# A change to a kernel

A Trainium2 kernel in raw Bass. Each change is traced through the code before it is run; then its result is given, and at the end why.

## The inputs

From the reference program:

~~~python
kernel_name = 'mk_early_fusion_d2_tok_img256_r4_0d98c2'
~~~

The reference program's inputs, by name, type and shape:

~~~text
x: float32 [4, 64, 56, 56]
txt: float32 [4, 32, 64]
L0_tok_W1: float32 [576, 64]
L0_tok_b1: float32 [64]
L0_tok_W2: float32 [64, 576]
L0_tok_b2: float32 [576]
L0_tok_W3: float32 [576, 64]
L0_tok_b3: float32 [64]
L0_attn_edge_index: int32 [2, 16384]
L0_attn_Wq: float32 [64, 64]
L0_attn_bq: float32 [64]
L0_attn_Wk: float32 [64, 64]
L0_attn_bk: float32 [64]
L0_attn_Wv: float32 [64, 64]
L0_attn_bv: float32 [64]
L0_attn_Wo: float32 [64, 64]
L0_attn_bo: float32 [64]
L0_attn_gamma: float32 [64]
L0_attn_beta: float32 [64]
L0_ffn_gate_w: float32 [64, 16]
L0_ffn_gate_b: float32 [16]
L0_ffn_w1: float32 [16, 64, 128]
L0_ffn_b1: float32 [16, 128]
L0_ffn_w2: float32 [16, 128, 64]
L0_ffn_b2: float32 [16, 64]
L0_ffn_gamma: float32 [64]
L0_ffn_beta: float32 [64]
L1_attn_Wq: float32 [64, 64]
L1_attn_Wk: float32 [64, 64]
L1_attn_Wv: float32 [64, 64]
L1_ffn_gate_w: float32 [64, 8]
L1_ffn_gate_b: float32 [8]
L1_ffn_W1: float32 [8, 64, 128]
L1_ffn_b1: float32 [8, 128]
L1_ffn_W2: float32 [8, 128, 64]
L1_ffn_b2: float32 [8, 64]
~~~

## The kernel

This version passes the check below. Parts that the changes do not touch are left out, as marked.

~~~python
from contextlib import ExitStack
import concourse.bass as bass
from concourse import mybir
F32 = mybir.dt.float32
F32R = mybir.dt.float32r
BF16 = mybir.dt.bfloat16
F16 = mybir.dt.float16
I32 = mybir.dt.int32
ALU = mybir.AluOpType
ACT = mybir.ActivationFunctionType
X = mybir.AxisListType.X
P = 128
BANK = 512
START = 1
MASKED = -1.0e30
LN_EPS = 1e-5
STAGE = 5
class Chain:
    def __init__(self, eng, sem, done=0, turn=None, per=0):
        self.eng, self.sem, self.done, self.turn, self.per, self.n = eng, sem, done, turn, per, 0
    def mark(self, ins):
        ins.then_inc(self.sem, 1)
        self.n += 1
        return ins
    def value(self):
        return self.done + self.n if self.turn is None else self.turn * self.per + (self.done + self.n)
    def wait(self):
        self.eng.wait_ge(self.sem, self.value())
    def link(self, ins):
        self.mark(ins)
        self.wait()
    def close(self):
        assert self.turn is None or self.n == self.per, (self.n, self.per)
        return self.n
def build(nc, I, out):
    B, C, IH, IW = I["x"].shape
    TXT = I["txt"].shape[1]
    D = C
    IMG = IH * IW
    N = IMG + TXT
    TPB = -(-N // P)
    LAST = N - (TPB - 1) * P
    NPAD = TPB * P
    T = B * TPB
# ... lines 45 to 54 left out
    E0, _, F = I["L0_ffn_w1"].shape
# ... lines 56 to 75 left out
    with ExitStack() as ctx:
        def sb(name, shape, dt=F32, stack=ctx):
            return stack.enter_context(nc.sbuf_tensor(name, shape, dt))
        def sem(name):
            return ctx.enter_context(nc.semaphore(name))
        bank = [ctx.enter_context(nc.psum_tensor(f"bank{i}", [P, BANK], F32)) for i in range(8)]
        H = sb("H", [P, T, D])
# ... lines 83 to 88 left out
        gb = sb("gb", [P, 4, D])
# ... lines 90 to 97 left out
        row_bias = sb("row_bias", [P, 2, D])
# ... lines 99 to 104 stand in the diff
        ln_var = sem("ln_var")
        ln_std = sem("ln_std")
# ... lines 107 to 157 left out
        def weights_sync(e):
            def load(dst, src, **kw):
                e.dma_start(dst, src, **kw).then_inc(w_loaded, 16)
# ... lines 161 to 213 left out
        def weights_gpsimd(e):
# ... lines 215 to 221 left out
            for b in range(B):
                e.memset(H[:, (b + 1) * TPB - 1, :], 0.0).then_inc(w_zeroed, 1)
# ... lines 224 to 248 left out
            e.tensor_tensor(WS[D:P, :], WF[D:P, :], WS[D:P, :].bitcast(F32), ALU.subtract).then_inc(w_rounded, 1)
# ... lines 250 to 273 left out
        def weights_vector(e):
# ... lines 275 to 290 left out
            for t in range(TPC):
                e.wait_ge(hot_used, HOTS + E_PER)
                e.tensor_scalar(mask0[:, t, :], bank[t][:, :], 0.5, MASKED, ALU.is_lt,
                                ALU.mult).then_inc(mask_thresholded, 1)
# ... lines 295 to 431 left out
        def tok_vector(e):
# ... lines 433 to 435 left out
            with e.Fori(0, TURNS) as i:
                def split(c):
# ... lines 438 to 442 left out
                    e.tensor_tensor(h1_lo[c % 2][:, :], h1[c % 2][:, :], hi[:, :].bitcast(F32),
                                    ALU.subtract).then_inc(t_split, 1)
# ... lines 445 to 455 left out
                for c in range(UC):
# ... lines 457 to 460 left out
                    for g in range(G5):
                        e.wait_ge(t_gate, i * (UC * G5) + (c * G5 + g + 1 + 4))
                        e.tensor_tensor(gated[c % 2][:, g, :].rearrange("p (h w) -> p h w", w=IW),
                                        gate[(c * G5 + g) % NG][:, :].rearrange("p (h w) -> p h w", w=IW),
                                        taps(g, u, j), ALU.mult).then_inc(t_gated, 1)
# ... lines 466 to 468 left out
                for u in range(UB):
                    for k in range(0, TPB, TPC):
                        r = u * TGROUPS + k // TPC
                        e.wait_ge(t_turned, i * (UB * TGROUPS) + (r + 1 + START))
                        whole = k + TPC < TPB
                        n, hi = (TPC, P) if whole else (1, IMG % P)
                        e.tensor_copy(H[0:hi, bass.ds(i * (UB * TPB) + (u * TPB + k), n), :],
                                      bank[2 + r % 2][0:hi, :].rearrange("p (t c) -> p t c", c=P)[:, 0:n, 0:D]
                                      ).then_inc(t_inH, 1)
        ctx_t.close()
        ctx_i.close()
# ... lines 480 to 540 stand in the diff
        def turner(name, stack, banks, chunks):
            CHUNKS_TURNED[0] += chunks
            return {"dup": [sb(f"{name}_dup{j}", [P, TPC, 2, D], F32, stack) for j in range(DUPS)],
                    "banks": banks, "before": CHUNKS_TURNED[0] - chunks, **t_sems}
        def turned_by(tr, done, n):
            return done + (tr["before"] + n)
        def double_chunk(e, tr, done, k, tokens, n):
            e.wait_ge(tr["turned"], turned_by(tr, done, max(k + 1 - DUPS, 0)))
            e.activation(tr["dup"][k % DUPS][:, 0:n, :, :], tokens.unsqueeze(2).broadcast_to([P, n, 2, D]),
# ... lines 550 to 561 left out
        def low_chunk(e, tr, done, k, n, hi, lo):
            e.wait_ge(tr["high"], turned_by(tr, done, k + 1))
            e.tensor_tensor(lo, tr["banks"][k % len(tr["banks"])][:, 0:n * P], hi.bitcast(F32),
                            ALU.subtract).then_inc(tr["low"], 1)
# ... lines 566 to 573 left out
        def ffn(name, E, w2, kind, into, k, C0, N0, P0, L0, norms):
# ... lines 575 to 580 left out
            LG = sb(f"{name}_LG", [P, T, E], F32, st)
            WH = sb(f"{name}_WH", [P, T, E], F32R, st)
# ... lines 583 to 662 left out
            def b_vector(e):
# ... lines 664 to 667 left out
                if kind == "gelu":
                    ch.link(e.tensor_reduce(top, L, X, ALU.max))
                    e.tensor_tensor(L, L, over_e(top), ALU.subtract).then_inc(g_exp, 1)
# ... lines 671 to 687 left out
                else:
                    e.tensor_tensor(ex, red[:, 3, :], top, ALU.subtract).then_inc(g_exp, 1)
# ... lines 690 to 711 left out
            def c_gpsimd(e):
# ... lines 713 to 715 left out
                def widen(c, par, fresh):
# ... lines 717 to 719 left out
                    for g in range(4):
                        src = (WH[:, :, :].bitcast(F32), LG[:, :, :])[g % 2]
                        a = e.tensor_copy(v[:, g, :, 0:E], tiles(src, c))
                    a.then_inc(ext_ready, 1)
                def beta(c):
                    h = tiles(H, c)
                    e.tensor_tensor(h, h, gb[:, 3, :].unsqueeze(1).broadcast_to([P, TPC, D]), ALU.add).then_inc(G["n_beta"], 1)
                widen(0, 0, True)
                def body(c, par, past, last):
                    if not last:
                        widen(c + 1, 1 - par, not past)
                    for p in range(1, PAIRS_E):
                        e.wait_ge(weighted, c * PAIRS_E + (P0 + p + 1))
                        e.wait_ge(summed, c * ADDS + (P0 - C0 + p - 1))
                        e.tensor_tensor(total[par][:, :], total[par][:, :], term[p % TR][:, :], ALU.add).then_inc(summed, 1)
                        if p == 2 and norms:
                            beta(c)
                loop_chunks(e, body)
            def c_tensor(e):
# ... lines 739 to 783 left out
                def body(c, par, past, last):
                    for x in range(E):
                        if x == min(4, E // 2 - 1) and past:
                            turn_out(c - 1, 1 - par)
                        if x == E - 7 and not last:
                            turn_tokens(c + 1)
                        if x == E - 3 and not last:
                            turn_weights(c + 1, 1 - par)
                        if x % 2 == 1 and x + 1 < E:
                            spread(c, par, x // 2 + 1)
                        elif x % 2 == 1 and not last:
                            spread(c + 1, 1 - par, 0)
                        if x + 2 < E:
                            hidden(c, par, x + 2)
                        elif not last:
                            hidden(c + 1, 1 - par, x + 2 - E)
                        output(c, x)
# ... lines 801 to 812 left out
            def norm_step(e, c, w, step):
                y, src = tiles(Y, c), tiles((Y, H)[w], c)
# ... lines 815 to 821 left out
                elif step == 2:
                    ch.link(e.tensor_tensor(csq[:, :, :], y, y, ALU.mult))
                    ch.link(e.tensor_reduce(s[:, 2, :], csq[:, :, :], X, ALU.add))
                    e.tensor_scalar(s[:, 3, :], s[:, 2, :], 1.0 / D, LN_EPS, ALU.mult, ALU.add).then_inc(G[f"n{w}_var"], 1)
# ... lines 826 to 833 left out
            def deviation(e, c, w):
                e.wait_ge(G[f"n{w}_var"], c + 1)
                e.activation(cs[w][:, 3, :], cs[w][:, 3, :], ACT.Sqrt).then_inc(G[f"n{w}_std"], 1)
            def c_scalar(e):
# ... lines 838 to 856 left out
                def body(c, par, past, last):
                    for x in range(E):
                        n = c * E + x
                        e.wait_ge(h_ready, n + (N0 + 1))
                        if not isinstance(n, int) or n >= RING:
                            e.wait_ge(used, n + (N0 - RING + 1))
                        e.activation(hid[x % RING][:, :], bank[x % 2][:, :], func,
                                     bias=bcol(name + "_b1", x)).then_inc(act_done, 1)
                        if x % 2 == 0 and x >= 2 and not copier_is_vector:
                            copy_spread(e, c, x // 2)
                        if x == 0 and not copier_is_vector and past:
                            copy_spread(e, c, 0)
                        if norms and past == 2 and x == 7:
                            deviation(e, c - 2, 1)
                        if norms and past and x == 13:
                            deviation(e, c - 1, 0)
                        if x == E - 8 and not last:
                            double(c + 1)
                        if x == E - 6 and not last:
                            high(c + 1, 1 - par)
                        if x == E - 2 and not last:
                            weights_in(c + 1, 1 - par)
# ... lines 879 to 882 left out
            def c_vector(e):
                def add_out(c):
                    e.wait_ge(y_turned, c + (C0 + 1))
                    both = bank[7][:, :].rearrange("p (t a d) -> p t a d", a=2, d=D)
                    e.tensor_tensor(tiles(into, c), tiles(into, c), both[:, :, 0, :], ALU.add).then_inc(y_half, 1)
                    e.wait_ge(y_half, c + (C0 + 1))
                    e.tensor_tensor(tiles(into, c), tiles(into, c), both[:, :, 1, :], ALU.add).then_inc(y_added, 1)
                    e.wait_ge(y_added, c + (C0 + 1))
                def low(c, par):
                    e.wait_ge(x_high, c + (C0 + 1))
                    e.tensor_tensor(XL[par][:, :], bank[6][:, :], XH[par][:, :].bitcast(F32),
                                    ALU.subtract).then_inc(x_low, 1)
# ... lines 895 to 897 left out
                def body(c, par, past, last):
                    for p in range(PAIRS_E):
                        m = c * PAIRS_E + p
                        if p == PAIRS_E - 3 and not last:
                            low(c + 1, 1 - par)
                        e.wait_ge(used, c * E + (N0 + 2 * p + 2))
                        e.wait_ge(wb_copied, m + (P0 + 1))
                        if p == 0:
                            if not isinstance(c, int) or c >= 2:
                                e.wait_ge(y_turned, c + (C0 - 1))
                            dst = total[par]
                        else:
                            dst = term[p % TR]
                            if p >= TR:
                                e.wait_ge(summed, c * ADDS + (P0 - C0 + p - TR))
                            elif past:
                                e.wait_ge(summed, c * ADDS + (P0 - C0))
                        e.scalar_tensor_tensor(out=dst[:, :], in0=bank[4 + p % 2][:, :], scalar=bcol(name + "_b2", p),
                                               in1=wb[p % 2][:, :], op0=ALU.add, op1=ALU.mult).then_inc(weighted, 1)
                        if copier_is_vector and not (last and p == PAIRS_E - 1):
                            copy_spread(e, c, p + 1)
                        if norms and past == 2:
                            for step in SECOND_NORM_AT[p]:
                                norm_step(e, c - 2, 1, step)
                        if p == min(2, PAIRS_E // 2 - 1) and past:
                            add_out(c - 1)
                        if norms and past:
                            for step in FIRST_NORM_AT[p]:
                                norm_step(e, c - 1, 0, step)
# ... lines 927 to 952 left out
        VS = {n: sem("v0_" + n) for n in "v_ready v_biased v_high v_low o_ready o_biased o_turned o_added".split()}
# ... lines 954 to 956 left out
        def later_tensor(e):
            with e.Fori(0, B // VB) as i:
                for u in range(VT + 3):
# ... lines 960 to 975 left out
                    if u >= 3:
                        s = u - 3
                        e.wait_ge(VS["o_biased"], i * VT + (s + 1 + START))
                        e.wait_ge(VS["o_added"], i * VT + max(s - 1, 0) + START)
# ... lines 980 to 982 left out
        def later_scalar(e):
# ... lines 984 to 1004 left out
        def later_vector(e):
            with e.Fori(0, B // VB) as i:
                for u in range(VT + 3):
# ... lines 1008 to 1010 left out
                    if 1 <= u <= VT:
# ... lines 1012 to 1017 left out
                        e.tensor_tensor(vVL[s % 2][:, 0:w], af[s % 2][:, 0:w], vVH[s % 2][:, 0:w].bitcast(F32),
                                        ALU.subtract).then_inc(VS["v_low"], 1)
                    if u >= 3:
# ... lines 1021 to 1023 left out
                        e.tensor_tensor(tokens, tokens, bank[6 + s % 2][:, :].rearrange("p (t c) -> p t c", c=P)[:, 0:n, 0:D],
                                        ALU.add).then_inc(VS["o_added"], 1)
        ctx_a = ExitStack()
# ... lines 1027 to 1034 left out
        ql = sb("a0_ql", [P, BANK], F32R, ctx_a)
        ks = sb("a0_ks", [P, BANK], F32R, ctx_a)
        kh = [sb(f"a0_kh{j}", [P, BANK], F32R, ctx_a) for j in range(2)]
        vx = sb("a0_vx", [P, TPC, HEADS, 32], F32, ctx_a)
        PR = 3
        prob = [sb(f"a0_prob{j}", [P, BANK], F32, ctx_a) for j in range(PR)]
        probT = [sb(f"a0_probT{j}", [P, TPC, BANK], F32, ctx_a) for j in range(2)]
        nmax = sb("a0_nmax", [P, TPC * HEADS], F32, ctx_a)
        oT = sb("a0_oT", [P, 2, BANK], F32, ctx_a)
# ... lines 1044 to 1061 stand in the diff
                    product(e, bank[2 + j][:, :], W("a0_" + name), AH[:, 0:BANK], AL[:, 0:BANK]).then_inc(A["qkv_ready"], 1)
                e.wait_ge(A["v_biased"], i + (1 + START))
# ... lines 1064 to 1090 left out
                e.wait_ge(A["w_added"], i + START)
# ... lines 1092 to 1121 left out
                e.wait_ge(A["w_biased"], i + (1 + START))
# ... lines 1123 to 1130 stand in the diff
                e.wait_ge(A["qkv_ready"], i * 3 + (2 + START))
# ... lines 1132 to 1134 left out
                for n in range(TILES + 1):
                    if n < TILES:
                        e.wait_ge(A["max_ready"], i * TILES + (n + 1 + START))
                        e.wait_ge(A["p_turned"], i * TILES + max(n - PR + 1, 0) + START)
                        e.activation(prob[n % PR][:, :], bank[n % 3][:, :], ACT.Exp,
# ... lines 1140 to 1145 stand in the diff
                e.wait_ge(A["att_turned"], i * TPC + (TPC + START))
# ... lines 1147 to 1152 stand in the diff
            e.wait_ge(A["p_turned"], i * TILES + (n + 1 + START))
            dst = probT[h % 2][:, :, t * P:(t + 1) * P]
            src = bank[3 + n % 3][:, :].rearrange("p (k q) -> p k q", k=TPC)
            if done == "p_copied_a":
                e.activation(dst, src, ACT.Copy).then_inc(A[done], 1)
# ... lines 1158 to 1164 stand in the diff
                e.wait_ge(A["q_biased"], i + (1 + START))
                e.tensor_copy(qh[:, :], qf[:, :]).then_inc(A["q_high"], 1)
                e.wait_ge(A["q_high"], i + (1 + START))
                e.tensor_tensor(ql[:, :], qf[:, :], qh[:, :].bitcast(F32), ALU.subtract).then_inc(A["q_low"], 1)
# ... lines 1169 to 1171 left out
                e.tensor_tensor(ks[D:P, :], kf[D:P, :], ks[D:P, :].bitcast(F32), ALU.subtract).then_inc(A["k_low"], 1)
# ... lines 1173 to 1177 left out
                for n in range(TILES + 1):
                    h = n // TPC
                    if n < TILES:
                        if n % TPC == 0:
                            e.wait_ge(A["s_ready"], i * TILES + max((h - 1) * TPC, 0) + START)
                            e.tensor_scalar(kh[h % 2][:, :], ks[:, :].bitcast(F32), head_rows[:, h:h + 1], None,
                                            ALU.mult).then_inc(A["kh_ready"], 1)
                        e.wait_ge(A["s_ready"], i * TILES + (n + 1 + START))
# ... lines 1186 to 1191 stand in the diff
                    e.reciprocal(rsum[:, t, :], o[:, :, DH]).then_inc(A["r_ready"], 1)
                    e.wait_ge(A["r_ready"], i * TPC + (t + 1 + START))
                    e.wait_ge(A["att_turned"], i * TPC + max(t - 1, 0) + START)
                    for m in range(2):
                        a = e.tensor_tensor(att[t % 2][:, m, :].rearrange("p (h d) -> p h d", d=DH), o[:, :, 0:DH],
                                            rsum[:, t, :].unsqueeze(2).broadcast_to([P, HEADS, DH]), ALU.mult)
                    a.then_inc(A["att_ready"], 1)
                e.wait_ge(A["att_high"], i + (1 + START))
                e.tensor_tensor(AL[:, 0:BANK], bank[2][:, :], AH[:, 0:BANK].bitcast(F32), ALU.subtract).then_inc(A["att_low"], 1)
                e.wait_ge(A["w_turned"], i + (1 + START))
# ... lines 1202 to 1207 stand in the diff
        hotk = [sb(f"far_hotk{j}", [P, NPAD], BF16, ctx_f) for j in range(2)]
# ... lines 1209 to 1229 left out
        ctx_f.close()
# ... lines 1231 to 1233 left out
        FS = dict(zip(f_names.split(), A.values()))
        SLOTS = E_PER + 1
        JOBS = NS + 1
# ... lines 1237 to 1242 stand in the diff
            for n in t_sems:
                e.sem_inc(t_sems[n], B * NS)
        def far_tensor(e):
            e.sem_inc(FS["hot_used"], 2)
            with e.Fori(0, TPB) as q:
                with e.Fori(0, E_PER // 2) as j:
# ... lines 1249 to 1304 left out
        def far_scalar(e):
            with e.Fori(0, TPB) as q:
                with e.Fori(0, B) as b:
# ... lines 1308 to 1316 left out
                    with e.Fori(0, HEADS) as h:
# ... lines 1318 to 1322 left out
                        for k, (c, w) in enumerate(SPANS):
                            e.wait_ge(FS["p_turned"], u * NS + (k + 1 + START))
# ... lines 1325 to 1330 stand in the diff
            s.mark(e.tensor_copy(eq[:, :], edges_f[:, 0, :]))
            for k, (c, w) in enumerate(SPANS):
                s.mark(e.tensor_scalar(ekr[:, k, :], edges_f[:, 1, :], float(-c), None, ALU.add))
# ... lines 1334 to 1336 left out
            with e.Fori(0, TPB) as q:
# ... lines 1338 to 1359 left out
                e.tensor_scalar(selfk[:, :], selfk[:, :], float(P), None, ALU.add).then_inc(FS["mask_ready"], 1)
                with e.Fori(0, B) as b:
# ... lines 1362 to 1387 left out
                    with e.Fori(0, HEADS) as h:
# ... lines 1389 to 1398 left out
                        e.tensor_reduce(f_nm[:, NS:NS + 1], f_nm[:, 0:NS], X, ALU.min).then_inc(FS["max_ready"], 1)
# ... lines 1400 to 1407 left out
                    e.tensor_tensor(f_al[:, :], bank[0][:, 0:P], f_ah[:, :].bitcast(F32), ALU.subtract).then_inc(FS["att_low"], 1)
                    e.wait_ge(FS["out_ready"], r + (1 + START))
                    o = far_out[:, bass.ds(b * TPB + q, 1), :].rearrange("p t d -> p (t d)")
                    y = Y[:, bass.ds(b * TPB + q, 1), :].rearrange("p t d -> p (t d)")
                    s.link(e.tensor_tensor(o, y, bank[1][:, 0:D], ALU.add))
                    s.link(e.tensor_tensor(o, o, row_bias[:, 1, :], ALU.add))
                    s.close()
                    e.sem_inc(FS["unit_done"], 1)
            for b in range(B):
# ... lines 1417 to 1422 stand in the diff
                stage(e)
        def near_or_far(e, near, far_):
            beyond = e.value_load(any_far[0:1, 0:1])
            with e.If(beyond <= 0):
                near(e)
            with e.If(beyond > 0):
                far_(e)
        f0 = ffn("f0", E0, f0_w2, "relu", Y, 0, 0, 0, 0, 0, True)
        ctx_b = ExitStack()
# ... lines 1432 to 1437 left out
        vf1 = [sb(f"a1_vf{j}", [P, BANK], F32, ctx_b) for j in range(2)]
        V = sb("a1_V", [P, TPB, D], F32, ctx_b)
        PB = 2
        pT = [sb(f"a1_pT{j}", [P, NS, BANK], F32, ctx_b) for j in range(PB)]
        vs = [sb(f"a1_vs{j}", [P, NS, D], F32, ctx_b) for j in range(2)]
        oS = sb("a1_oS", [P, 4, BANK], F32, ctx_b)
        nm = [sb(f"a1_nm{j}", [P, NS], F32, ctx_b) for j in range(2)]
        sm = [sb(f"a1_sm{j}", [P, NS], F32, ctx_b) for j in range(2)]
        fc = [sb(f"a1_fc{j}", [P, NS], F32, ctx_b) for j in range(2)]
# ... lines 1447 to 1452 stand in the diff
                   "max_ready exp_ready min_ready f_ready dve scaled pv_done o_ready o_copied o_turned o_added")
        Z = {n: sem("a1_" + n) for n in b_names.split()}
# ... lines 1455 to 1461 left out
        for j in range(TPB):
            first_chunk.append(at_chunk)
            at_chunk += len(widths(j))
# ... lines 1465 to 1470 stand in the diff
            e.memset(laterf[:, :], 0.0).then_inc(Z["set"], 1)
# ... lines 1472 to 1480 left out
            with e.Fori(0, B) as i:
                for j in range(TPB):
# ... lines 1483 to 1485 left out
                    e.tensor_tensor(vs[j % 2][:, 0:nc_, :], V[:, j, :].unsqueeze(1).broadcast_to([P, nc_, D]),
                                    fc[j % 2][:, 0:nc_].unsqueeze(2).broadcast_to([P, nc_, D]),
# ... lines 1488 to 1494 stand in the diff
                    e.wait_ge(b_tr["low"], turned_by(b_tr, i * NS, k + 1))
# ... lines 1496 to 1501 left out
                def values(k):
                    e.wait_ge(Z["v_stored"], i * NS + max(k - 1, 0) + START)
                    e.wait_ge(Z["v_copied"], i * NS + (k + 1 + START))
                    for t in range(SPANS[k][1] // P):
                        mm = e.transpose(bank[5 + k % 2][:, t * P:(t + 1) * P], vf1[k % 2][:, t * P:(t + 1) * P], ident[:, :])
                    mm.then_inc(Z["v_turned"], 1)
# ... lines 1508 to 1550 left out
                for q in range(4):
                    e.wait_ge(Z["o_added"], i * 4 + max(q - 1, 0) + START)
                    e.wait_ge(Z["o_copied"], i * 4 + (q + 1 + START))
                    for t in range(TPC if q < 3 else 1):
# ... lines 1555 to 1562 stand in the diff
                    n = w // P
                    double_chunk(e, b_tr, i * NS, k, Y[:, bass.ds(i * TPB + k * TPC, n), :], n)
# ... lines 1565 to 1578 left out
                for j in range(TPB):
                    for c, w in enumerate(widths(j)):
# ... lines 1581 to 1585 left out
                            if c == 0:
                                e.wait_ge(Z["dve"], i * (TPB * SMALL) + (j - 1) * SMALL + START)
# ... lines 1588 to 1593 stand in the diff
                    e.activation(fc[j % 2][:, 0:nc_], nm[j % 2][:, 0:nc_], ACT.Exp, bias=tot[j % 2][:, 0:1],
                                 scale=-1.0).then_inc(Z["f_ready"], 1)
                for q in range(4):
                    e.wait_ge(Z["pv_done"], i * CHUNKS + (CHUNKS + START))
                    if q < 3:
                        a = e.activation(oS[:, q, :], bank[4 + q][:, :], ACT.Copy)
# ... lines 1600 to 1608 stand in the diff
                    hi = P if k < NS - 1 else LAST
                    e.tensor_copy(V[0:hi, k * TPC:k * TPC + n, :],
                                  bank[5 + k % 2][0:hi, :].rearrange("p (t c) -> p t c", c=P)[:, 0:n, 0:D]
                                  ).then_inc(Z["v_stored"], 1)
                low_chunk(e, b_tr, i * NS, 0, SPANS[0][1] // P, QH[:, 0:BANK], QL[:, 0:BANK])
                for k, (c, w) in enumerate(SPANS):
                    if k + 1 < NS:
                        c2, w2 = SPANS[k + 1]
# ... lines 1617 to 1623 left out
                    e.tensor_tensor(QL[:, c:c + w], qf1[k % 2][:, 0:w], QH[:, c:c + w].bitcast(F32),
                                    ALU.subtract).then_inc(Z["q_low"], 1)
                    e.wait_ge(Z["k_high"], i * NS + (k + 1 + START))
                    e.tensor_tensor(KS[D:P, c:c + w], kf1[k % 2][D:P, 0:w], KS[D:P, c:c + w].bitcast(F32),
                                    ALU.subtract).then_inc(Z["k_low"], 1)
# ... lines 1629 to 1631 left out
                def tile_sums(j):
                    nc_ = len(widths(j))
                    r = j % 2
                    ch = Chain(e, Z["dve"], START + j * SMALL, i, TPB * SMALL)
                    e.wait_ge(Z["f_ready"], i * TPB + (j + 1 + START))
                    ch.link(e.tensor_tensor(sm[r][:, 0:nc_], sm[r][:, 0:nc_], fc[r][:, 0:nc_], ALU.mult))
                    ch.link(e.tensor_reduce(tot[r][:, 1:2], sm[r][:, 0:nc_], X, ALU.add))
# ... lines 1639 to 1644 stand in the diff
                        src = bank[n % RS][:, 0:w]
                        e.wait_ge(Z["s_ready"], i * CHUNKS + (n + 1 + START))
                        if j == 0:
                            src = pT[0][:, c, 0:w]
                            e.wait_ge(Z["pv_done"], i * CHUNKS + START)
                            if c == 0:
                                a = e.tensor_tensor(src, bank[n % RS][:, 0:w], laterf[:, 0:w], ALU.add)
                            else:
                                a = e.tensor_scalar(src, bank[n % RS][:, 0:w], first_key[:, :], None, ALU.add)
                            a.then_inc(Z["masked"], 1)
                            e.wait_ge(Z["masked"], i * NS + (n + 1 + START))
                        e.tensor_reduce(nm[j % 2][:, c:c + 1], src, X, ALU.max, negate=True).then_inc(Z["max_ready"], 1)
# ... lines 1657 to 1659 left out
                    e.tensor_reduce(tot[j % 2][:, 0:1], nm[j % 2][:, 0:len(ws)], X, ALU.min).then_inc(Z["min_ready"], 1)
                tile_sums(TPB - 1)
                for q in range(4):
                    e.wait_ge(Z["o_turned"], i * 4 + (q + 1 + START))
                    if q < 3:
                        h = H[:, bass.ds(i * TPB + 2 * q * TPC, 2 * TPC), :].rearrange("p (a t) d -> p t a d", a=2)
                        o = bank[q % 2][:, :].rearrange("p (t a d) -> p t a d", a=2, d=D)
                        e.tensor_tensor(h, h, o, ALU.add).then_inc(Z["o_added"], 1)
# ... lines 1668 to 1693 stand in the diff
                if st[which] is not None:
# ... lines 1695 to 1697 left out
        def _(e):
            run(e, 0)
            for b in range(B):
                e.dma_start(out[b, 0:(TPB - 1) * P, :].rearrange("(t p) d -> p t d", p=P),
                            H[:, b * TPB:(b + 1) * TPB - 1, :]).then_inc(stored, 16)
                e.dma_start(out[b, (TPB - 1) * P:N, :], H[0:LAST, (b + 1) * TPB - 1, :]).then_inc(stored, 16)
            e.wait_ge(stored, 2 * B * 16)
        @block.gpsimd
        def _(e):
            run(e, 1)
        @block.scalar
        def _(e):
            run(e, 2)
        @block.vector
        def _(e):
            run(e, 3)
        @block.tensor
        def _(e):
# ... lines 1716 to 1722 left out
def kernel(**inputs):
# ... lines 1724 to 1729 left out
    for name in _INS:
        a = _np.ascontiguousarray(inputs[name])
        arrays[f"in_{name}_dram"] = a
        ins[name] = nc.dram_tensor(f"in_{name}_dram", a.shape, _mybir.dt.from_np(a.dtype), kind="ExternalInput").ap()
# ... lines 1734 to 1739 left out
~~~

## The check

Each version is built for the chip and then run in the instruction-level simulator with its race detector on. The run must end, and the outputs must be finite and agree with the reference within bounds. A version can fail by a data race, a semaphore race, a deadlock, NaN or inf, wrong values, a read of memory that it has not written, or a refusal by the build. The simulator fills memory that was never written with NaN and refuses most reads of bytes that still belong to an earlier tile. The race detector takes semaphore waits and drains, with what follows from them, as order. Queue order serves between TensorE's matmuls and transposes, except in the row-tile case below; on another engine it does not order a compute instruction's write after an earlier compute instruction's read, whatever the distance. It also counts as data races, when nothing orders them, two engines on one PSUM bank and 32-partition quadrant, reads included; two matmuls from different row tiles of one tiling mode into one bank and quadrant; and two Pool instructions in which different Q7 cores both read or both write the same 16 partitions, the cores being counted from each operand's start partition. A wait on an engine's compute instruction covers its earlier compute instructions. Most reads of SBUF or PSUM bytes last written under another tensor's name are refused, padding included.

## Change 1, to the kernel above

~~~diff
--- before.py
+++ after.py
@@ -99,6 +99,8 @@
         any_far = sb("any_far", [1, 1], I32)
         stage_done = sem("stage_done")
         stored = sem("stored")
+        norm_sems = [{n: sem(f"norm{j}_{n}") for n in ("dve", "var", "std")} for j in range(2)]
+        beta_in = sem("beta_in")
         ln_dve = sem("ln_dve")
         ln_centred = sem("ln_centred")
         ln_squared = sem("ln_squared")
@@ -480,61 +482,75 @@
         assert TPB % TPC == 1
         Y = sb("Y", [P, T, D])
         stat = sb("stat", [P, 4, T])
-        NORMS = 4
-        LN_LINKS = B + 1 + B + 1
+        ctx_n = ExitStack()
+        squares = [sb(f"squares{j}", [P, TPB, D], F32, ctx_n) for j in range(2)]
+        ctx_n.close()
         def rows_of(t, b):
-            return t[:, b * TPB:(b + 1) * TPB, :]
-        def over_d(t2, b):
-            return t2[:, b * TPB:(b + 1) * TPB].unsqueeze(2).broadcast_to([P, TPB, D])
-        def over_t(v):
-            return v.unsqueeze(1).broadcast_to([P, TPB, D])
-        def norm_vector(e, k, src, affine=None):
-            ch = Chain(e, ln_dve, k * LN_LINKS)
+            return t[:, b * TPB:(b + 1) * TPB, :] if isinstance(b, int) else t[:, bass.ds(b * TPB, TPB), :]
+        def over_d(t2, n=TPB):
+            return t2.unsqueeze(2).broadcast_to([P, n, D])
+        def over_t(v, n=TPB):
+            return v.unsqueeze(1).broadcast_to([P, n, D])
+        def of_entry(t2, b):
+            return t2[:, b * TPB:(b + 1) * TPB]
+        def norm_vector(e):
+            ch = Chain(e, ln_dve)
             for b in range(B):
-                ch.mark(e.tensor_reduce(stat[:, 0, b * TPB:(b + 1) * TPB], rows_of(src, b), X, ALU.add))
+                ch.mark(e.tensor_reduce(of_entry(stat[:, 0, :], b), rows_of(H, b), X, ALU.add))
             ch.wait()
             ch.link(e.tensor_scalar(stat[:, 1, :], stat[:, 0, :], 1.0 / D, None, ALU.mult))
             for b in range(B):
-                e.tensor_tensor(rows_of(Y, b), rows_of(src, b), over_d(stat[:, 1, :], b),
+                e.tensor_tensor(rows_of(Y, b), rows_of(H, b), over_d(of_entry(stat[:, 1, :], b)),
                                 ALU.subtract).then_inc(ln_centred, 1)
             for b in range(B):
-                e.wait_ge(ln_squared, k * B + b + 1)
-                ch.mark(e.tensor_reduce(stat[:, 2, b * TPB:(b + 1) * TPB], squares[k][b % 2][:, :, :], X, ALU.add))
+                e.wait_ge(ln_squared, b + 1)
+                ch.mark(e.tensor_reduce(of_entry(stat[:, 2, :], b), squares[b % 2][:, :, :], X, ALU.add))
             ch.wait()
             e.tensor_scalar(stat[:, 3, :], stat[:, 2, :], 1.0 / D, LN_EPS, ALU.mult, ALU.add).then_inc(ln_var, 1)
-            e.wait_ge(ln_std, k + 1)
+            e.wait_ge(ln_std, 1)
             ch.link(e.reciprocal(stat[:, 3, :], stat[:, 3, :]))
             for b in range(B):
-                e.tensor_tensor(rows_of(Y, b), rows_of(Y, b), over_d(stat[:, 3, :], b), ALU.mult).then_inc(ln_scaled, 1)
-            if affine is not None:
-                for b in range(B):
-                    e.wait_ge(ln_scaled, k * B + b + 1)
-                    e.tensor_tensor(rows_of(Y, b), rows_of(Y, b), over_t(gb[:, affine, :]), ALU.mult).then_inc(ln_gamma, 1)
-                for b in range(B):
-                    e.wait_ge(ln_gamma, (affine // 2) * B + b + 1)
-                    e.wait_ge(ln_beta, (affine // 2) * B + b + 1)
-                    e.tensor_tensor(rows_of(H, b), rows_of(H, b), rows_of(Y, b), ALU.add).then_inc(ln_gamma_in, 1)
-        def norm_scalar(e, k):
+                ch.mark(e.tensor_tensor(rows_of(Y, b), rows_of(Y, b), over_d(of_entry(stat[:, 3, :], b)), ALU.mult))
+        def norm_scalar(e):
             for b in range(B):
-                e.wait_ge(ln_centred, k * B + b + 1)
+                e.wait_ge(ln_centred, b + 1)
                 if b >= 2:
-                    e.wait_ge(ln_dve, k * LN_LINKS + B + 1 + b - 1)
-                e.activation(squares[k][b % 2][:, :, :], rows_of(Y, b), ACT.Square).then_inc(ln_squared, 1)
-            e.wait_ge(ln_var, k + 1)
+                    e.wait_ge(ln_dve, B + 1 + b - 1)
+                e.activation(squares[b % 2][:, :, :], rows_of(Y, b), ACT.Square).then_inc(ln_squared, 1)
+            e.wait_ge(ln_var, 1)
             e.activation(stat[:, 3, :], stat[:, 3, :], ACT.Sqrt).then_inc(ln_std, 1)
-        def norm_gpsimd(e, affine):
-            for b in range(B):
-                e.tensor_tensor(rows_of(H, b), rows_of(H, b), over_t(gb[:, affine + 1, :]), ALU.add).then_inc(ln_beta, 1)
-        ln_scaled = sem("ln_scaled")
-        ln_gamma = sem("ln_gamma")
-        ln_gamma_in = sem("ln_gamma_in")
-        ln_beta = sem("ln_beta")
-        squares = []
-        ctx_n = ExitStack()
-        squares_now = [sb(f"squares{j}", [P, TPB, D], F32, ctx_n) for j in range(2)]
-        for k in range(NORMS):
-            squares.append(squares_now)
-        ctx_n.close()
+        class EntryNorm:
+            def __init__(self, src, sems, dve, before, affine):
+                self.src, self.sems, self.dve, self.before, self.affine = src, sems, dve, before, affine
+                self.steps, self.links = (7, 9) if affine else (5, 7)
+            def step(self, e, b, k):
+                y, x, s = rows_of(Y, b), rows_of(self.src, b), self.stats
+                ch = Chain(e, self.sems["dve"], START + self.dve + (0, 2, 3, 4, 5, 7, 8)[k], b, self.links)
+                if k == 0:
+                    ch.link(e.tensor_reduce(s[:, 0, :], x, X, ALU.add))
+                    ch.link(e.tensor_scalar(s[:, 1, :], s[:, 0, :], 1.0 / D, None, ALU.mult))
+                elif k == 1:
+                    ch.link(e.tensor_tensor(y, x, over_d(s[:, 1, :]), ALU.subtract))
+                elif k == 2:
+                    ch.link(e.tensor_tensor(self.squares[:, :, :], y, y, ALU.mult))
+                elif k == 3:
+                    ch.link(e.tensor_reduce(s[:, 2, :], self.squares[:, :, :], X, ALU.add))
+                    e.tensor_scalar(s[:, 3, :], s[:, 2, :], 1.0 / D, LN_EPS, ALU.mult, ALU.add).then_inc(self.sems["var"], 1)
+                elif k == 4:
+                    e.wait_ge(self.sems["std"], b + (self.before + 1 + START))
+                    ch.link(e.reciprocal(s[:, 3, :], s[:, 3, :]))
+                    ch.link(e.tensor_tensor(y, y, over_d(s[:, 3, :]), ALU.mult))
+                elif k == 5:
+                    ch.link(e.tensor_tensor(y, y, over_t(gb[:, 0, :]), ALU.mult))
+                    e.wait_ge(beta_in, b + 1)
+                else:
+                    ch.link(e.tensor_tensor(rows_of(H, b), rows_of(H, b), y, ALU.add))
+            def root(self, e, b):
+                e.wait_ge(self.sems["var"], b + (self.before + 1 + START))
+                e.activation(self.stats[:, 3, :], self.stats[:, 3, :], ACT.Sqrt).then_inc(self.sems["std"], 1)
+            def whole(self, e, b):
+                for k in range(self.steps):
+                    self.step(e, b, k)
         DUPS = 2
         CHUNKS_TURNED = [START]
         t_sems = {n: sem("x_" + n) for n in ("doubled", "turned", "high", "low")}
@@ -1044,18 +1060,34 @@
         rsum = sb("a0_rsum", [P, TPC, HEADS], F32, ctx_a)
         att = [sb(f"a0_att{j}", [P, 2, D], F32, ctx_a) for j in range(2)]
         ot = sb("a0_ot", [P, BANK], F32, ctx_a)
+        norm_y = EntryNorm(Y, norm_sems[0], 0, 0, True)
+        norm_f = EntryNorm(H, norm_sems[1], 0, 0, False)
+        norm_y.stats, norm_f.stats = [sb(f"a0_stats{j}", [P, 4, TPB], F32, ctx_a) for j in range(2)]
+        norm_y.squares = norm_f.squares = sb("a0_squares", [P, TPB, D], F32, ctx_a)
         ctx_a.close()
         a_names = ("vx_set qkv_ready q_biased k_biased v_biased q_high q_low k_high k_low v_turned v_stored "
                    "kh_ready s_ready max_ready exp_ready p_turned p_copied_a p_copied_v o_ready "
                    "o_copied o_turned r_ready att_ready att_turned att_high att_low w_ready w_biased w_turned w_added")
         A = {n: sem("a0_" + n) for n in a_names.split()}
         TILES = HEADS * TPC
+        def add_beta(e):
+            for b in range(B):
+                e.tensor_tensor(rows_of(H, b), rows_of(H, b), over_t(gb[:, 1, :]), ALU.add).then_inc(beta_in, 1)
+            e.wait_ge(beta_in, B)
+        NORM_Y_AT = {2: 0, 4: 1, 6: 2, 8: 3, 13: 4, 14: 5, 15: 6}
+        NORM_F_AT = {17: 0, 18: 1, 20: 2, 22: 3, 27: 4}
+        ROOT_Y_AT, ROOT_F_AT = 11, 25
+        def over_entries(e, body):
+            body(0, None)
+            with e.Fori(1, B) as i:
+                body(i, i - 1)
         def a0_gpsimd(e):
+            add_beta(e)
             e.memset(vx[:, :, :, :], 0.0).then_inc(A["vx_set"], 1)
             e.wait_ge(A["vx_set"], 1 + START)
             e.memset(vx[:, :, :, DH:DH + 1], 1.0).then_inc(A["vx_set"], 1)
         def a0_tensor(e):
-            with e.Fori(0, B) as i:
+            def entry(i, before):
                 turn_chunk(e, a_tr, i, 0, TPC)
                 e.wait_ge(a_tr["low"], turned_by(a_tr, i, 1))
                 for j, name in enumerate("qkv"):
@@ -1123,8 +1155,9 @@
                 for t in range(TPC):
                     mm = e.transpose(bank[5][:, t * P:(t + 1) * P], ot[:, t * P:(t + 1) * P], ident[:, :])
                 mm.then_inc(A["w_turned"], 1)
+            over_entries(e, entry)
         def a0_scalar(e):
-            with e.Fori(0, B) as i:
+            def entry(i, before):
                 e.wait_ge(A["w_ready"], i + START)
                 double_chunk(e, a_tr, i, 0, Y[:, bass.ds(i * TPB, TPC), :], TPC)
                 high_chunk(e, a_tr, i, 0, TPC, AH[:, :])
@@ -1140,6 +1173,10 @@
                                      bias=nmax[:, n:n + 1]).then_inc(A["exp_ready"], 1)
                     if n >= 1 and (n - 1) % 2 == 0:
                         copy_probs(e, i, n - 1, "p_copied_a")
+                    if before is not None and n == ROOT_Y_AT:
+                        norm_y.root(e, before)
+                    if before is not None and n == ROOT_F_AT:
+                        norm_f.root(e, before)
                 for g in range(2):
                     e.wait_ge(A["o_ready"], i * HEADS + 4 * (g + 1) + START)
                     e.activation(oT[:, g, :], bank[6 + g][:, :], ACT.Copy).then_inc(A["o_copied"], 1)
@@ -1147,6 +1184,9 @@
                 e.activation(AH[:, 0:BANK], bank[2][:, :], ACT.Copy).then_inc(A["att_high"], 1)
                 e.wait_ge(A["w_ready"], i + (1 + START))
                 e.activation(ot[:, :], bank[3][:, :], ACT.Identity, bias=bcol("a0_bo")).then_inc(A["w_biased"], 1)
+            over_entries(e, entry)
+            norm_y.root(e, B - 1)
+            norm_f.root(e, B - 1)
         def copy_probs(e, i, n, done):
             h, t = divmod(n, TPC)
             e.wait_ge(A["o_ready"], i * HEADS + max(h - 1, 0) + START)
@@ -1158,7 +1198,7 @@
             else:
                 e.tensor_copy(dst, src).then_inc(A[done], 1)
         def a0_vector(e):
-            with e.Fori(0, B) as i:
+            def entry(i, before):
                 low_chunk(e, a_tr, i, 0, TPC, AH[:, :], AL[:, :])
                 e.wait_ge(A["qkv_ready"], i * 3 + (1 + START))
                 e.tensor_scalar(qf[:, :], bank[2][:, :], bcol("a0_bq"), SCALE, ALU.add, ALU.mult).then_inc(A["q_biased"], 1)
@@ -1186,6 +1226,10 @@
                         e.tensor_reduce(nmax[:, n:n + 1], bank[n % 3][:, :], X, ALU.max, negate=True).then_inc(A["max_ready"], 1)
                     if n >= 1 and (n - 1) % 2 == 1:
                         copy_probs(e, i, n - 1, "p_copied_v")
+                    if before is not None and n in NORM_Y_AT:
+                        norm_y.step(e, before, NORM_Y_AT[n])
+                    if before is not None and n in NORM_F_AT:
+                        norm_f.step(e, before, NORM_F_AT[n])
                 for t in range(TPC):
                     o = bank[t % 2][:, 0:2 * P].rearrange("p (h x) -> p h x", x=32)
                     e.wait_ge(A["o_turned"], i * TPC + (t + 1 + START))
@@ -1202,6 +1246,9 @@
                 yt = Y[:, bass.ds(i * TPB, TPC), :]
                 e.tensor_tensor(yt, yt, bank[5][:, :].rearrange("p (t c) -> p t c", c=P)[:, :, 0:D],
                                 ALU.add).then_inc(A["w_added"], 1)
+            over_entries(e, entry)
+            norm_y.whole(e, B - 1)
+            norm_f.whole(e, B - 1)
         ctx_f = ExitStack()
         fmask = sb("far_mask", [P, NPAD], BF16, ctx_f)
         hotq = [sb(f"far_hotq{j}", [P, P], BF16, ctx_f) for j in range(2)]
@@ -1237,6 +1284,7 @@
         JOB_LINKS, QUERY_LINKS, OUT_LINKS, HEAD_LINKS = 4, 3, 2, 3
         UNIT_LINKS = NS * JOB_LINKS + QUERY_LINKS + OUT_LINKS
         def far_gpsimd(e):
+            add_beta(e)
             e.memset(f_vt[:, :, :, :], 1.0).then_inc(FS["set"], 1)
             e.iota(selfk[:, :], pattern=[[-BANK, NS]], base=0, channel_multiplier=1,
                    allow_small_or_imprecise_dtypes=True).then_inc(FS["set"], 1)
@@ -1325,6 +1373,9 @@
                             e.activation(f_prob[:, c:c + w], bank[k][:, 0:w], ACT.Copy).then_inc(FS["copied"], 1)
                     e.wait_ge(FS["att_turned"], r + (1 + START))
                     e.activation(f_ah[:, :], bank[0][:, 0:P], ACT.Copy).then_inc(FS["att_high"], 1)
+            for b in range(B):
+                norm_y.root(e, b)
+                norm_f.root(e, b)
         def far_vector(e):
             e.wait_ge(FS["set"], 2 + START)
             s = Chain(e, FS["dve"], START)
@@ -1417,6 +1468,9 @@
                 a = e.tensor_copy(rows_of(Y, b), rows_of(far_out, b))
             a.then_inc(FS["zeroed"], 1)
             e.wait_ge(FS["zeroed"], TPB + (1 + START))
+            for b in range(B):
+                norm_y.whole(e, b)
+                norm_f.whole(e, b)
         def near_only(e, stage):
             beyond = e.value_load(any_far[0:1, 0:1])
             with e.If(beyond <= 0):
@@ -1447,6 +1501,9 @@
         tot = [sb(f"a1_tot{j}", [P, 4], F32, ctx_b) for j in range(2)]
         later = sb("a1_later", [P, P], BF16, ctx_b)
         laterf = sb("a1_laterf", [P, BANK], F32, ctx_b)
+        norm_g = EntryNorm(H, norm_sems[0], B * 9, B, False)
+        norm_g.stats = sb("a1_stats", [P, 4, TPB], F32, ctx_b)
+        norm_g.squares = sb("a1_squares", [P, TPB, D], F32, ctx_b)
         first_key = sb("a1_first", [P, 1], F32, ctx_b)
         ctx_b.close()
         b_names = ("set qkv_ready q_scaled k_copied v_copied q_high q_low k_high k_low v_turned v_stored s_ready masked "
@@ -1465,6 +1522,8 @@
         CHUNKS = at_chunk
         RS = 4
         SMALL = 4
+        NORM_G_AT = {8: 0, 10: 1, 12: 2, 14: 3, 20: 4}
+        ROOT_G_AT = 17
         def a1_gpsimd(e):
             e.memset(V[:, :, :], 0.0).then_inc(Z["set"], 1)
             e.memset(oS[:, :, :], 0.0).then_inc(Z["set"], 1)
@@ -1488,7 +1547,7 @@
                                     ALU.mult).then_inc(Z["scaled"], 1)
         def a1_tensor(e):
             e.wait_ge(Z["set"], 8 + START)
-            with e.Fori(0, B) as i:
+            def entry(i, before):
                 def projections(k):
                     c, w = SPANS[k]
                     hi, lo = QH[:, c:c + w], QL[:, c:c + w]
@@ -1555,8 +1614,9 @@
                         mm = e.transpose(bank[q % 2][:, t * P:(t + 1) * P], oS[:, q, t * P:(t + 1) * P], ident[:, :])
                     mm.then_inc(Z["o_turned"], 1)
                 e.wait_ge(Z["o_added"], i * 4 + (4 + START))
+            over_entries(e, entry)
         def a1_scalar(e):
-            with e.Fori(0, B) as i:
+            def entry(i, before):
                 e.wait_ge(Z["s_ready"], i * CHUNKS + START)
                 def tokens(k):
                     c, w = SPANS[k]
@@ -1588,6 +1648,8 @@
                         src = p if j == 0 else bank[n % RS][:, 0:w]
                         e.activation(p, src, ACT.Exp, bias=nm[j % 2][:, c:c + 1],
                                      accum_out=sm[j % 2][:, c:c + 1]).then_inc(Z["exp_ready"], 1)
+                    if before is not None and j == ROOT_G_AT:
+                        norm_g.root(e, before)
                     e.wait_ge(Z["min_ready"], i * TPB + (j + 1 + START))
                     e.wait_ge(Z["scaled"], i * TPB + max(j - 1, 0) + START)
                     nc_ = len(widths(j))
@@ -1600,9 +1662,11 @@
                     else:
                         a = e.activation(oS[0:D, q, 0:LAST], bank[4 + q][0:D, 0:LAST], ACT.Copy)
                     a.then_inc(Z["o_copied"], 1)
+            over_entries(e, entry)
+            norm_g.root(e, B - 1)
         def a1_vector(e):
             e.wait_ge(Z["set"], 8 + START)
-            with e.Fori(0, B) as i:
+            def entry(i, before):
                 def store_values(k):
                     e.wait_ge(Z["v_turned"], i * NS + (k + 1 + START))
                     n = SPANS[k][1] // P
@@ -1639,6 +1703,8 @@
                     ch.link(e.reciprocal(tot[r][:, 2:3], tot[r][:, 1:2]))
                     ch.mark(e.tensor_scalar(fc[r][:, 0:nc_], fc[r][:, 0:nc_], tot[r][:, 2:3], None, ALU.mult))
                 for j in range(TPB):
+                    if before is not None and j in NORM_G_AT:
+                        norm_g.step(e, before, NORM_G_AT[j])
                     ws = widths(j)
                     for c, w in enumerate(ws):
                         n = first_chunk[j] + c
@@ -1668,26 +1734,25 @@
                     else:
                         h = H[0:LAST, bass.ds(i * TPB + 2 * q * TPC, 1), :].rearrange("p t d -> p (t d)")
                         e.tensor_tensor(h, h, bank[q % 2][0:LAST, 0:D], ALU.add).then_inc(Z["o_added"], 1)
+            over_entries(e, entry)
+            norm_g.whole(e, B - 1)
         def started():
             return [t_split, t_logit, t_out, t_turned, t_gated, *t_sems.values(), *VS.values(), *A.values(),
+                    *norm_sems[0].values(), *norm_sems[1].values(),
                     *(G[n] for n in ("logit", "lt_biased", "lt_turned", "stored")), *Z.values()]
         stages = [
             (weights_sync, weights_gpsimd, weights_scalar, weights_vector, weights_tensor),
             (tok_sync, tok_gpsimd, tok_scalar, tok_vector, tok_tensor),
         ]
-        def norm(k, src, affine=None):
-            return (None, (lambda e: norm_gpsimd(e, affine)) if affine is not None else None,
-                    lambda e: norm_scalar(e, k), lambda e: norm_vector(e, k, src, affine), None)
         f1 = ffn("f1", E1, f1_w2, "gelu", H, 1, NCH, NCH * E0, NCH * E0 // 2, GATE_LINKS, False)
-        stages += [norm(0, H), (None, None, lambda e: near_only(e, later_scalar), lambda e: near_only(e, later_vector),
+        stages += [(None, None, norm_scalar, norm_vector, None), (None, None, lambda e: near_only(e, later_scalar), lambda e: near_only(e, later_vector),
                                   lambda e: near_only(e, later_tensor)),
                    (None, lambda e: near_or_far(e, a0_gpsimd, far_gpsimd), lambda e: near_or_far(e, a0_scalar, far_scalar),
-                    lambda e: near_or_far(e, a0_vector, far_vector), lambda e: near_or_far(e, a0_tensor, far_tensor)),
-                   norm(1, Y, 0)]
-        stages += [norm(2, H), f0["a"], f0["b"], f0["c"]]
+                    lambda e: near_or_far(e, a0_vector, far_vector), lambda e: near_or_far(e, a0_tensor, far_tensor))]
+        stages += [f0["a"], f0["b"], f0["c"]]
         stages += [(None, a1_gpsimd, a1_scalar, a1_vector, a1_tensor)]
-        stages += [norm(3, H), f1["a"], f1["b"], f1["c"]]
-        stages = stages[:{1: 2, 2: 6, 3: 10, 4: 11}.get(STAGE, 99)]
+        stages += [f1["a"], f1["b"], f1["c"]]
+        stages = stages[:{1: 2, 2: 5, 3: 8, 4: 9}.get(STAGE, 99)]
         block = ctx.enter_context(nc.Block())
         def run(e, which):
             for k, st in enumerate(stages):
~~~

### Trace

1. Hunks in order.
- `norm_sems` (2×3 semaphores) and `beta_in` are added.
- The four-fold norm helper shrinks to one pre-norm. `EntryNorm` gives per-entry steps on `Y`, `H`, `stats`, `squares`.
- a0 gains `a0_stats0/1`, `a0_squares`, `add_beta`, step tables and `over_entries`.
- a0 tensor/scalar/vector bodies become `entry(i, before)`, with norm steps and roots inserted. After the loop, scalar gets two roots and vector gets two `whole(e, B - 1)` calls.
- far: `add_beta`, roots, and `whole` per entry.
- a1: `norm_g`, `a1_stats`, `a1_squares`; the same restructuring, then a root and `norm_g.whole(e, B - 1)`.
- `started()` lists the norm semaphores; the stages norm 1, 2, 3 disappear.

2. Chain arithmetic. Do the offsets `(0, 2, 3, 4, 5, 7, 8)[k]` match the marks? Step 0 marks 2, step 1 marks 1, step 2 marks 1, step 3 marks 1, step 4 marks 2, step 5 marks 1, step 6 marks 1. Prefix sums are 0, 2, 3, 4, 5, 7, 8, total 9. Without affine the total is 7. For entry 1 of `norm_y` the first link waits for 9 + START + 1 = 11, the value after START and ten links. `norm_g` shares `norm_sems[0]` after B·9 links, with `dve=B * 9` and `before=B`. For b=0, `var` is awaited at B + 1 + START. These counts agree, and START comes from `started()`. `beta_in` is outside that list, and its waits use b+1 and B without START, which also agrees.

3. Loop placement in a0. Could the inserted steps deadlock? Vector emits `var` of `norm_y` at n=8; scalar takes the root at n=11; vector takes `std` at n=13. For `norm_f`: var at 22, root at 25, std at 27. Scalar at 11 needs `max_ready` 12 and the var from vector's n=8. Vector at 13 needs scores whose score bank (`bank[n % 3]`) was used by tile 10, and the root at scalar's 11. Neither waits on the other's later trip. Sufficiently late tiles exist if TILES exceeds 27; `HEADS` is in omitted lines, but two groups of four heads (`HEADS + 4 * (g + 1)`, g in 0..1) and BANK/P = 4 tiles give 32. This closes.

4. Loop placement in a1. The output uses 3·2·TPC tiles plus one, so TPB = 25. Step 3 falls at j=14, root at 17, step 4 at 20. The root precedes `min_ready` of j=17 on scalar, and vector's step 3 lies three tiles earlier. No cycle.

5. Shared buffers. Does `norm_f` writing `a0_squares` collide with `norm_y` reading it? Step 3 of `norm_y` links its reduction, and `norm_f` step 2 comes later on the same engine, after that wait. `stats[:, 3, :]` goes vector to scalar under `var` and back under `std`. `stats[:, 2, :]` is linked before its scalar form reads it. Each row is written before it is read, under its own name.

6. Beta. Pool writes `H` per entry with `beta_in`; vector waits `beta_in >= b + 1` in step 5, before step 6 adds `y` into `H`. No other printed a0 line touches `H` before that. `norm_f` reads `H` after step 6's link. Closed by that wait.

7. Within the loop, does `norm_y` step 0 at n=2 of entry i read `Y` of entry i-1 safely? The writer is vector's `e.tensor_tensor(yt, yt, ...).then_inc(A["w_added"], 1)`. Between them vector waits on its own later increment, `e.wait_ge(A["q_biased"], i + (1 + START))`, and a wait covers the engine's earlier instructions. Ordered. In a1, the `ch.link` waits of `tile_sums` for earlier tiles of entry i do the same before j=8.

8. After the loop, does the same hold for entry B-1 in a1? The hunk's context shows the body's end: at q=3, `e.tensor_tensor(h, h, bank[q % 2][0:LAST, 0:D], ALU.add).then_inc(Z["o_added"], 1)`, followed directly by `over_entries(e, entry)` and `norm_g.whole(e, B - 1)`. Step 0 opens with `ch.link(e.tensor_reduce(s[:, 0, :], x, X, ALU.add))`, where x is all of `H` for entry B-1. `Chain` waits only after an instruction, never before the first one. Vector's last preceding wait is `e.wait_ge(Z["o_turned"], i * 4 + (q + 1 + START))` at q=3. TensorE reached that increment having waited `o_added >= i * 4 + max(q - 1, 0) + START`, which is two adds of this entry, q=0 and q=1. The q=2 add (tiles 16 to 23) and the q=3 add (tile 24, rows 0 to LAST-1) are therefore covered by no wait before vector reads them. Only TensorE waits for all four.

9. Does queue order save that read? The Trainium skill's Vector engine page says the per-op DRAIN does not make a same-engine read after write safe: a reader without a semaphore sees the writer's tail stale. Earlier versions had a stage boundary between these two instructions, because norm 3 was its own stage entry; the change removed that. `over_entries` itself prints only `e.Fori(1, B)` and the body, with no wait or drain. The far path, in contrast, has `e.wait_ge(FS["zeroed"], ...)` before its `whole`.

10. a0 has the same shape. Vector's last instruction is the `yt` add with `w_added`; then `norm_y.whole(e, B - 1)` reduces `rows_of(Y, B - 1)`, which holds those TPC tiles. The preceding visible wait, `A["w_turned"]`, orders bank 5, not this write. So it is unordered as well on the near path. The a1 case does not depend on near or far.

11. Other risks. Static int entry 0 makes `bass.ds(0, ...)` and integer waits, both ordinary. New operands are SBUF tensors on vector, scalar and Pool, with no PSUM on Pool. The space total cannot be formed; each squares buffer is 25·64·4 = 6400 bytes per partition if D is 64.

12. Weighing. Counts, roots and in-loop placement hold. The peeled tail does not: the last entry's norm reads `H` (and `Y` in a0) right behind vector's own writes without a wait, on every schedule. A race report is expected before any value comparison.

Verdict before the run: it fails with a data race (chance of passing: 7 in 100).

### Result

The version failed with a data race.

~~~text
RaceCondition: Single-core race (core 0)
READ(Y) without proper synchronization with prior op WRITE(Y) which is DVE instruction #1028, but this READ is only synchronized with DVE instructions through #1027.
Prior Instruction I-6462 : DVE TensorTensor out=[dt.float32@Y_set:R[DVE_tmp_6469][[6400, 128], [1, 256]]] in=[dt.float32@Y_set:R[DVE_tmp_6469][[6400, 128], [1, 256]], dt.float32@bank5_set:[[512, 128], [128, 4], [1, 64]]] op=AluOpType.add  update:S[a0_w_added]++1
Current Instruction I-6473 : DVE TensorReduce out=[dt.float32@a0_stats0_set:[[100, 128], [1, 25]]] in=[dt.float32@Y_set+4800:[[6400, 128], [64, 25], [1, 64]]] op=AluOpType.add axis=AxisListType.X  update:S[norm0_dve]++1
~~~

## Trying a fix

Step 10 found this fault: the unsynchronized `WRITE(Y)`, instruction #1028, is the `yt` add that raises `a0_w_added`; the `READ(Y)` is step 0 of `norm_y` into `a0_stats0`, ordered only through #1027. Step 8 names its twin in a1. Each tail lacks a wait on its last add.

~~~diff
--- before.py
+++ after.py
@@ -1248,4 +1248,5 @@
                                 ALU.add).then_inc(A["w_added"], 1)
             over_entries(e, entry)
+            e.wait_ge(A["w_added"], B + START)
             norm_y.whole(e, B - 1)
             norm_f.whole(e, B - 1)
@@ -1736,4 +1737,5 @@
                         e.tensor_tensor(h, h, bank[q % 2][0:LAST, 0:D], ALU.add).then_inc(Z["o_added"], 1)
             over_entries(e, entry)
+            e.wait_ge(Z["o_added"], B * 4 + START)
             norm_g.whole(e, B - 1)
         def started():
~~~

`w_added` rises once per entry and `o_added` four times, so after B entries the waits ask for exactly the final counts, START included; both cover the vector engine's earlier adds. The increments come from instructions already issued, so no cycle arises, and no buffer or semaphore is added. The main risk is a later fault in a1, which the run never reached: its peeled entry, the inserted steps or a left-out line. The printed counts and orders there agree. Chance of passing: 86 in 100.

The patched version passed the check.

The run confirms that, with both waits, the kernel passes, in simulation and not on a chip. The patch cures the fault: each wait asks for the last add that the next reduce reads, and the inserted in-loop norm steps stay as the change placed them. No run tested the a1 wait alone, so its need rests on the code.

## Why change 1 failed

The rule is the check's: order comes from semaphore waits and drains, and on Vector the queue gives none; the message applies this to a read after a write. Before the change, the norms stood in stages of their own, behind a boundary whose code in `run` is partly left out.

The Trainium skill's Vector engine page calls a same-engine read after write unsafe without a semaphore. Its measured cases read a scalar statistic or a written tail at once, while this reduce starts at the first column, so harm on a chip is unclear.

The trace in hindsight. The verdict was right. Step 10 names the reported pair; step 8 reaches the same fault in a1 first, and its count of covered adds holds. Stage order puts a0 ahead of a1, so a0 is what the message shows. The patched version closes both tails and passes without further waits inside the loops, which bears out the in-loop order of step 7 and the placement of steps 3 and 4. Step 9's old stage boundary rests partly on left-out lines of `run`, and its stale tail is stated for any reader, while the page measured it for a copy of the tail. The result settles that a wait before the last add does not cover it; the a1 fault was never reported by a run.

To carry over. When a stage is folded in behind a loop on one engine other than TensorE, check that each read after the loop of bytes that the loop wrote has a wait or drain before it that covers the last write to them, since a chain that waits only after each link leaves its first link bare.
